# A change to a kernel

A Trainium2 kernel in Tile for eight cores. Each change is traced through the code before it is run; then its result is given, and at the end why.

## The inputs

From the reference program:

~~~python
kernel_name = 'mk_conv_seq_d2_conv_nchw512_r2_c874f6'
~~~

The reference program's inputs, by name, type and shape, before any split over the cores:

~~~text
x: bfloat16 [4, 256, 32, 32]
L0_conv_gn_w: bfloat16 [256]
L0_conv_gn_b: bfloat16 [256]
L0_conv_wq: bfloat16 [256, 256]
L0_conv_bq: bfloat16 [256]
L0_conv_wk: bfloat16 [256, 256]
L0_conv_bk: bfloat16 [256]
L0_conv_wv: bfloat16 [256, 256]
L0_conv_bv: bfloat16 [256]
L0_conv_wo: bfloat16 [256, 256]
L0_conv_bo: bfloat16 [256]
L1_conv_wb: bfloat16 [32, 256]
L1_conv_bb: bfloat16 [32]
L1_conv_wc: bfloat16 [32, 256]
L1_conv_bc: bfloat16 [32]
L1_conv_wd: bfloat16 [256, 256]
L1_conv_bd: bfloat16 [256]
L1_conv_alpha: bfloat16 [1]
L1_conv_beta: bfloat16 [1]
~~~

## The kernel

This version passes the check below.

~~~python
import numpy as np
import ml_dtypes
import concourse.tile as tile
from concourse import bass, mybir
from concourse.libnrt import PhysicalAddress, get_dma_mask_from_physical, logical_to_physical_core_id
BF = mybir.dt.bfloat16
F32 = mybir.dt.float32
AF = mybir.ActivationFunctionType
ALU = mybir.AluOpType
AX = mybir.AxisListType
ET = mybir.EngineType
EPS = 1e-5
def input_shard_spec():
    return {"x": (("core_a", "core_b"), None, None, None)}
def _phys(arm, rank):
    base = arm.logical - arm.logical % 8
    p = logical_to_physical_core_id(base + rank, arm.node_id_4, trn_type="TRN2")
    return PhysicalAddress.from_phys(p, node_id=arm.node_id_4), p
def kernel(tc, ins, outs):
    nc = tc.nc
    PE, ACT, DVE, POOL, SP = nc.tensor, nc.scalar, nc.vector, nc.gpsimd, nc.sync
    cst_np = np.concatenate(
        [np.eye(128), np.kron(np.eye(16), np.ones((8, 8))) / 8.0, (np.arange(128) % 64 == 32)[:, None] * np.ones((1, 2))],
        axis=1,
    ).astype(ml_dtypes.bfloat16)
    cst_d = nc.inline_tensor(cst_np, name="cst_c")
    with (
        tc.sbuf_pool(name="w", bufs=1) as wp,
        tc.sbuf_pool(name="work", bufs=2) as kp,
        tc.psum_pool(name="ps", bufs=2) as pp,
        tc.manual_schedule(engines={ET.PE, ET.Activation, ET.DVE, ET.SP, ET.Pool}),
    ):
        body(tc, nc, ins, outs[0], cst_d, wp, kp, pp, PE, ACT, DVE, POOL, SP)
def body(tc, nc, ins, out, cst_d, wp, kp, pp, PE, ACT, DVE, POOL, SP):
    def W(shape, dt, name):
        return wp.tile(list(shape), dt, name=name)
    def psT(shape=(128, 1024), dt=BF):
        return pp.tile(list(shape), dt, name="T", tag="T")
    def psO(shape=(128, 512), dt=F32):
        return pp.tile(list(shape), dt, name="O", tag="O")
    def psS():
        return pp.tile([128, 1024], F32, name="S", tag="S")
    x_sb = W([128, 2, 1024], BF, "x_sb")
    fcx = [W([128, 4, 128], BF, "fcx0"), W([128, 4, 128], BF, "fcx1")]
    fdx = [W([128, 4, 514], BF, "fdx0"), W([128, 4, 514], BF, "fdx1")]
    x1T = fdx[0][:, :, 258:514]
    x1To = fdx[1][:, :, 258:514]
    gA = W([128, 8, 2, 256], BF, "gA")
    gB = W([128, 8, 2, 256], BF, "gB")
    attT = W([128, 2, 2, 128], BF, "attT")
    cc_cm = tc.collective(
        replica_groups=[list(range(8))],
        shared_outs=[fcx[1][:], fdx[1][:], attT[:], gA[:], gB[:]],
        sems=18,
    )
    cc = cc_cm.__enter__()
    warm = W([128, 512], BF, "warm")
    DVE.memset(warm[:], 0.0)
    ACT.preload_act_table_set("natural_log_exp_and_others")
    xv = ins["x"][0].rearrange("(t p) h w -> p t (h w)", p=128)
    for t in range(2):
        for hh in range(2):
            SP.dma_start(out=x_sb[:, t, hh * 512 : hh * 512 + 512], in_=xv[:, t, hh * 512 : hh * 512 + 512])
    def wload(eng, name):
        t = W([128, 2, 256], BF, name)
        eng.dma_start(out=t[:], in_=ins[name][:, :].rearrange("(t p) c -> p t c", p=128))
        return t
    def row(ap):
        return ap.rearrange("(t p) -> t p", t=1)
    wk = wload(SP, "L0_conv_wk")
    wq = wload(SP, "L0_conv_wq")
    cst = W([128, 258], BF, "cst")
    SP.dma_start(out=cst[:], in_=cst_d[:, :])
    eye = cst[:, 0:128]
    va = W([6, 128], BF, "va")
    for i, n in enumerate(["L0_conv_gn_w", "L0_conv_gn_b", "L0_conv_bq"]):
        POOL.dma_start(out=va[2 * i : 2 * i + 2, :], in_=ins[n][:].rearrange("(t p) -> t p", p=128))
    vb = W([5, 128], BF, "vb")
    POOL.memset(vb[:], 0.0)
    POOL.dma_start(out=vb[0:1, 0:32], in_=row(ins["L1_conv_bb"][:]))
    for i, n in enumerate(["L0_conv_bv", "L1_conv_bd"]):
        POOL.dma_start(out=vb[2 * i + 1 : 2 * i + 3, :], in_=ins[n][:].rearrange("(t p) -> t p", p=128))
    wo = wload(SP, "L0_conv_wo")
    wv = wload(SP, "L0_conv_wv")
    bo_row = W([1, 256], BF, "bo_row")
    ab = W([1, 2], BF, "ab")
    SP.dma_start(out=bo_row[:], in_=row(ins["L0_conv_bo"][:]))
    SP.dma_start(out=ab[:, 0:1], in_=row(ins["L1_conv_alpha"][:]))
    SP.dma_start(out=ab[:, 1:2], in_=row(ins["L1_conv_beta"][:]))
    wd = wload(SP, "L1_conv_wd")
    wbc = W([64, 256], BF, "wbc")
    SP.dma_start(out=wbc[0:32, :], in_=ins["L1_conv_wb"][:, :])
    SP.dma_start(out=wbc[32:64, :], in_=ins["L1_conv_wc"][:, :])
    halfv = DVE.partition_id() % 2
    halfp = POOL.partition_id() % 2
    halft = PE.partition_id() % 2
    ones = W([1, 128], BF, "ones")
    DVE.memset(ones[:], 1.0)
    POOL.memset(fdx[0][:, :, 256:258], 1.0)
    wbT = W([128, 2, 2, 128], BF, "wbT")
    nmx = W([128, 4, 128], BF, "nmx")
    ind = W([128, 1], F32, "ind")
    ws = psS()
    for _ in range(8):
        PE.matmul(ws[:, 0:512], lhsT=warm[:, 0:128], rhs=warm[:], start=True, stop=True)
    grp = W([128, 128], F32, "grp")
    st = W([128, 4, 6], F32, "st")
    m0 = W([128, 2], F32, "m0")
    mv = W([128, 2, 2], F32, "mv")
    sa = W([128, 2], F32, "sa")
    junk = W([128, 512], BF, "junk")
    xT = W([128, 8, 256], BF, "xT")
    def sqm(m):
        DVE.scalar_tensor_tensor(out=m[:, 1:2], in0=m[:, 0:1], scalar=m[:, 0:1], in1=m[:, 1:2], op0=ALU.mult, op1=ALU.add)
    DVE.bn_stats(out=st[:, 0, :], in_=x_sb[:, 0, 0:512])
    ACT.activation(out=junk[:], in_=x_sb[:, 0, 512:1024], func=AF.Copy, scale=1.0 / 1024, accum_out=sa[:, 0:1])
    ACT.activation(out=junk[:], in_=x_sb[:, 0, 512:1024], func=AF.Square, scale=1.0 / 32, accum_out=sa[:, 1:2])
    DVE.bn_stats(out=st[:, 2, :], in_=x_sb[:, 1, 0:512])
    DVE.bn_aggr(out=m0[:], in_=st[:, 0, :])
    DVE.bn_stats(out=st[:, 3, :], in_=x_sb[:, 1, 512:1024])
    sqm(m0[:])
    DVE.bn_aggr(out=mv[:, 1, :], in_=st[:, 2:4, :].rearrange("p a b -> p (a b)"))
    DVE.scalar_tensor_tensor(out=mv[:, 0, :], in0=m0[:], scalar=0.5, in1=sa[:], op0=ALU.mult, op1=ALU.add)
    sqm(mv[:, 1, :])
    ACT.copy(out=grp[:], in_=cst[:, 128:256])
    MT = W([128, 2, 256], BF, "MT")
    MTs = [W([128, 256], BF, "MTs0"), W([128, 256], BF, "MTs1")]
    mps = psS()[:].rearrange("p (a b) -> p a b", a=2)
    for t in range(2):
        for o in range(2):
            PE.matmul(mps[:, t, 0:256], lhsT=wq[:, o, t * 128 : t * 128 + 128], rhs=wk[:, o, :], start=o == 0, stop=o == 1)
    ACT.mul(out=MT[:], in_=mps[:, :, 0:256], mul=1.0 / 16.0)
    gps = psO((128, 8))
    g4 = gps[:, 0:4].rearrange("p (a b) -> p a b", b=2)
    PE.matmul(gps[:, 0:4], lhsT=grp[:], rhs=mv[:].rearrange("p a b -> p (a b)"), start=True, stop=True)
    vps = psT((128, 16))
    PE.transpose(vps[:, 0:6], va[:], eye[0:6, 0:6])
    xtp = [psT(), None]
    def xtr(t):
        for b in range(8):
            PE.transpose(xtp[t][:, b * 128 : b * 128 + 128], x_sb[:, t, b * 128 : b * 128 + 128], eye)
    xtr(0)
    def wtr(w, tp):
        for o in range(2):
            for t in range(2):
                PE.transpose(tp[:, t, o * 128 : o * 128 + 128], w[:, o, t * 128 : t * 128 + 128], eye)
    wop = psO((128, 2, 256), BF)
    wtr(wo, wop)
    gm = W([128, 2], F32, "gm")
    var = W([128, 2], F32, "var")
    nm2 = W([128, 2], F32, "nm2")
    lv = W([128, 2], F32, "lv")
    rstd = W([128, 2], F32, "rstd")
    vc = W([128, 6], F32, "vc")
    vd = W([128, 5], F32, "vd")
    gw16 = W([128, 2], F32, "gw16")
    bq16 = W([128, 2], BF, "bq16")
    gbb = W([128, 2], BF, "gbb")
    DVE.tensor_copy(out=gm[:], in_=g4[:, :, 0])
    DVE.tensor_scalar(out=gw16[:], in0=vps[:, 0:2], scalar1=1.0 / 16, scalar2=None, op0=ALU.mult)
    DVE.scalar_tensor_tensor(out=nm2[:], in0=gm[:], scalar=-1.0, in1=gm[:], op0=ALU.mult, op1=ALU.mult)
    DVE.tensor_scalar(out=bq16[:], in0=vps[:, 4:6], scalar1=1.0 / 16, scalar2=None, op0=ALU.mult)
    DVE.scalar_tensor_tensor(out=var[:], in0=g4[:, :, 1], scalar=EPS, in1=nm2[:], op0=ALU.add, op1=ALU.add)
    DVE.tensor_copy(out=gbb[:], in_=vps[:, 2:4])
    DVE.tensor_copy(out=vc[:], in_=vps[:, 0:6])
    im = ACT.mul(out=MTs[0][:], in_=mps[:, 0, 0:256], mul=gw16[:, 0:1])
    ACT.activation(out=lv[:], in_=var[:], func=AF.Ln)
    ACT.activation(out=rstd[:], in_=lv[:], func=AF.Exp, scale=-0.5)
    im2 = DVE.tensor_scalar(out=MTs[1][:], in0=mps[:, 1, 0:256], scalar1=gw16[:, 1:2], scalar2=None, op0=ALU.mult)
    tc.declare_no_dep(im2.ins, im.ins, reason="separate PSUM banks")
    for t in range(2):
        cs = slice(t * 128, t * 128 + 128)
        for o in range(2):
            PE.matmul(gps[:, 4 + t : 5 + t], lhsT=wk[:, o, cs], rhs=bq16[:, o : o + 1], start=o == 0, stop=False)
        for o in range(2):
            PE.matmul(gps[:, 4 + t : 5 + t], lhsT=MT[:, o, cs], rhs=gbb[:, o : o + 1], start=False, stop=o == 1)
    POOL.tensor_copy(out=vb[0:1, 64:96], in_=vb[0:1, 0:32])
    POOL.memset(wbT[:], 0.0)
    POOL.memset(nmx[:], 0.0)
    POOL.tensor_copy(out=ind[:], in_=cst[:, 256:257])
    PE.transpose(vps[:, 6:11], vb[:], eye[0:5, 0:5])
    uw = W([128, 2], F32, "uw")
    DVE.tensor_copy(out=uw[:], in_=gps[:, 4:6])
    DVE.tensor_copy(out=vd[:], in_=vps[:, 6:11])
    xtp[1] = psT()
    xtr(1)
    woT = W([128, 2, 256], BF, "woT")
    ACT.copy(out=woT[:], in_=wop[:])
    z = W([128, 2, 512], BF, "z")
    def mkz(b):
        for t in range(2):
            DVE.tensor_scalar(
                out=z[:, t, b * 256 : b * 256 + 256], in0=x_sb[:, t, bass.ds(halfv * 512 + b * 256, 256)],
                scalar1=gm[:, t : t + 1], scalar2=rstd[:, t : t + 1], op0=ALU.subtract, op1=ALU.mult,
            )
    mkz(0)
    s = W([128, 2], F32, "s")
    us = W([128, 2], F32, "us")
    DVE.tensor_tensor(out=s[:], in0=rstd[:], in1=vc[:, 0:2], op=ALU.mult)
    DVE.tensor_tensor(out=us[:], in0=uw[:], in1=s[:], op=ALU.mult)
    u = [W([128, 512], BF, "u0"), W([128, 512], BF, "u1")]
    def mku(b):
        qs = slice(b * 256, b * 256 + 256)
        ups = [psO((128, 256)), psO((128, 256))]
        for k in range(2):
            for t in range(2):
                PE.matmul(ups[t][:], lhsT=MTs[k][:, t * 128 : t * 128 + 128], rhs=z[:, k, qs], start=k == 0, stop=k == 1)
        ACT.activation(out=u[0][:, qs], in_=ups[0][:], func=AF.Identity, scale=s[:, 0:1], bias=us[:, 0:1])
        DVE.tensor_scalar(out=u[1][:, qs], in0=ups[1][:], scalar1=uw[:, 1:2], scalar2=s[:, 1:2], op0=ALU.add, op1=ALU.mult)
    mku(0)
    mkz(1)
    M2 = W([128, 2, 256], BF, "M2")
    M2s = W([128, 2, 256], BF, "M2s")
    ps = psS()[:, 0:512].rearrange("p (a b) -> p a b", a=2)
    for t in range(2):
        for m in range(2):
            PE.matmul(ps[:, t, :], lhsT=wv[:, m, t * 128 : t * 128 + 128], rhs=woT[:, m, :], start=m == 0, stop=m == 1)
    ACT.copy(out=M2[:], in_=ps)
    for t in range(2):
        ACT.mul(out=M2s[:, t, :], in_=ps[:, t, :], mul=s[:, t : t + 1])
    tb = W([128, 2], F32, "tb")
    tbc = W([128, 4, 128], BF, "tbc")
    POOL.tensor_tensor(out=tb[:], in0=gm[:], in1=s[:], op=ALU.mult)
    POOL.tensor_tensor(out=tb[:], in0=vc[:, 2:4], in1=tb[:], op=ALU.subtract)
    for t in range(2):
        POOL.tensor_copy(out=tbc[:, t, :], in_=tb[:, t : t + 1].to_broadcast([128, 128]))
    for t in range(2):
        POOL.tensor_copy(out=tbc[:, 2 + t, :], in_=vd[:, 1 + t : 2 + t].to_broadcast([128, 128]))
    S = [None] * 4
    nm = [None] * 4
    P = [None] * 4
    l = [None] * 4
    r = [None] * 4
    pt = [None] * 4
    y0 = [None] * 4
    nh = [None] * 4
    fps = [None] * 4
    def sS(i, split=False):
        S[i] = psS()
        q = slice(i * 128, i * 128 + 128)
        if split:
            nh[i] = kp.tile([128, 3], F32, name="nh", bufs=4)
        for hh in range(2):
            ks = slice(hh * 512, hh * 512 + 512)
            for t in range(2):
                im = PE.matmul(S[i][:, ks], lhsT=u[t][:, q], rhs=x_sb[:, t, ks], start=t == 0, stop=t == 1)
                if split and hh:
                    tc.declare_no_dep(im.ins, ir.ins, reason="separate PSUM banks")
            if split:
                ir = DVE.tensor_reduce(out=nh[i][:, hh : hh + 1], in_=S[i][:, ks], axis=AX.X, op=ALU.max, negate=True)
        if split:
            mnh(i)
    def mx(i):
        nm[i] = kp.tile([128, 1], F32, name="nm", bufs=4)
        DVE.tensor_reduce(out=nm[i][:], in_=S[i][:], axis=AX.X, op=ALU.max, negate=True)
    def mnh(i):
        nm[i] = kp.tile([128, 1], F32, name="nm", bufs=4)
        DVE.tensor_tensor(out=nm[i][:], in0=nh[i][:, 0:1], in1=nh[i][:, 1:2], op=ALU.min)
    def ex(i):
        P[i] = kp.tile([128, 1024], BF, name="P")
        l[i] = kp.tile([128, 1], F32, name="l", bufs=4)
        ACT.activation(out=P[i][:], in_=S[i][:], func=AF.Exp, bias=nm[i][:, 0:1], accum_out=l[i][:])
    def rc(i):
        r[i] = kp.tile([128, 1], F32, name="r", bufs=4)
        DVE.reciprocal(out=r[i][:], in_=l[i][:])
    def sT(i):
        tp = psT()
        for j in range(8):
            PE.transpose(tp[:, j * 128 : j * 128 + 128], P[i][:, j * 128 : j * 128 + 128], eye)
        p2 = kp.tile([128, 1024], BF, name="pt")
        DVE.tensor_copy(out=p2[:], in_=tp[:])
        pt[i] = [p2[:, j * 128 : j * 128 + 128] for j in range(8)]
    def sPV(i, mid=None):
        o = psO((128, 2, 128))
        for ct in range(2):
            if ct and mid:
                mid()
            for j in range(8):
                PE.matmul(o[:, ct, :], lhsT=xT[:, j, ct * 128 : ct * 128 + 128], rhs=pt[i][j], start=j == 0, stop=j == 7)
        y0[i] = kp.tile([128, 2, 128], BF, name="y0")
        ACT.copy(out=y0[i][:], in_=o[:])
    def sX(i):
        o = psO((128, 256))
        for ct in range(2):
            PE.matmul(o[:], lhsT=y0[i][:, ct, :], rhs=M2s[:, ct, :], start=ct == 0, stop=ct == 1)
        DVE.scalar_tensor_tensor(out=x1T[:, i, :], in0=o[:], scalar=r[i][:, 0:1], in1=xres[:, i, :], op0=ALU.mult, op1=ALU.add)
    x1 = W([128, 2, 512], BF, "x1")
    fb = W([128, 512], BF, "fb")
    def sTr(i):
        tp = psT((128, 2, 128))
        for t in range(2):
            PE.transpose(tp[:, t, :], x1T[:, i, t * 128 : t * 128 + 128], eye)
        (DVE.tensor_copy if i % 2 else ACT.copy)(out=x1[:, :, i * 128 : i * 128 + 128], in_=tp[:])
    def sF(i):
        if i < 2:
            o = psS()
            fps[i] = [o[:, 0:128], o[:, 128:256], o[:, 512:768]]
        elif i == 2:
            o = psO()
            fps[i] = [o[:, 0:128], o[:, 128:256], o[:, 256:512]]
        else:
            o = psT((128, 512), F32)
            fps[i] = [psO((128, 128))[:], o[:, 128:256], o[:, 256:512]]
    def fmm(i, ks):
        q = slice(i * 128, i * 128 + 128)
        for k in ks:
            for t in range(2):
                if k < 2:
                    PE.matmul(fps[i][k], lhsT=wbT[:, t, 1 - k], rhs=x1[:, t, q], start=t == 0, stop=t == 1)
                else:
                    PE.matmul(fps[i][2], lhsT=x1[:, t, q], rhs=wdT[:, t, :], start=t == 0, stop=t == 1)
    evds = []
    def evc(i, eng=ACT):
        if eng is ACT:
            ACT.activation(out=fcx[0][:, i, :], in_=fps[i][0], func=AF.Identity, bias=ind[:, 0:1])
        else:
            DVE.tensor_scalar(out=fcx[0][:, i, :], in0=fps[i][0], scalar1=ind[:, 0:1], scalar2=None, op0=ALU.add)
    def evd(i):
        evds.append(ACT.copy(out=fdx[0][:, i, 0:256], in_=fps[i][2]))
    def evb(i, eng=ACT):
        dst = fb[:, i * 128 : i * 128 + 128]
        if eng is DVE:
            im = DVE.tensor_scalar(out=dst, in0=fps[i][1], scalar1=vd[:, 0:1], scalar2=None, op0=ALU.add)
            tc.declare_no_dep(im.ins, evds[i].ins, reason="separate PSUM banks")
        else:
            ACT.activation(out=dst, in_=fps[i][1], func=AF.Identity, bias=vd[:, 0:1])
    sS(0, True)
    ACT.copy(out=xT[:, :, 0:128], in_=xtp[0][:].rearrange("p (a b) -> p a b", b=128))
    mku(1)
    DVE.tensor_copy(out=xT[:, :, 128:256], in_=xtp[1][:].rearrange("p (a b) -> p a b", b=128))
    sS(1)
    ex(0)
    mx(1)
    c2p = psO((128, 260))
    PE.matmul(c2p[:, 256:258], lhsT=ones[:], rhs=ab[:], start=True, stop=True)
    PE.matmul(c2p[:, 0:256], lhsT=ones[:], rhs=bo_row[:], start=True, stop=False)
    for m in range(2):
        PE.matmul(c2p[:, 0:256], lhsT=tbc[:, 2 + m, :], rhs=woT[:, m, :], start=False, stop=False)
    for m in range(2):
        PE.matmul(c2p[:, 0:256], lhsT=tbc[:, m, :], rhs=M2[:, m, :], start=False, stop=m == 1)
    c2c = W([128, 260], F32, "c2c")
    abv = c2c[:, 256:258]
    ACT.copy(out=c2c[:, 0:258], in_=c2p[:, 0:258])
    abd = W([128, 2], F32, "abd")
    POOL.tensor_scalar(out=abd[:], in0=vd[:, 3:5], scalar1=abv[:, 0:1], scalar2=None, op0=ALU.mult)
    xres = W([128, 4, 256], F32, "xres")
    for i in range(4):
        POOL.tensor_tensor(out=xres[:, i, :], in0=xT[:, bass.ds(halfp * 4 + i, 1), :].rearrange("p a b -> p (a b)"), in1=c2c[:, 0:256], op=ALU.add)
    wdT = W([128, 2, 256], BF, "wdT")
    wdp = psO((128, 2, 256), BF)
    wtr(wd, wdp)
    rc(0)
    DVE.tensor_scalar(out=wdT[:], in0=wdp[:], scalar1=abv[:, 0:1], scalar2=None, op0=ALU.mult)
    sT(0)
    ex(1)
    sS(2)
    mx(2)
    rc(1)
    tp = psO((128, 2, 64), BF)
    for t in range(2):
        PE.transpose(tp[:, t, :], wbc[:, t * 128 : t * 128 + 128], eye[0:64, 0:64])
    for t in range(2):
        DVE.tensor_copy(
            out=wbT[:, t].rearrange("p a (r k) -> p a r k", r=2)[:, :, :, 0:32],
            in_=tp[:, t, :].rearrange("p (a r k) -> p a r k", a=2, r=1).to_broadcast([128, 2, 2, 32]),
        )
    sT(1)
    sS(3)
    ex(2)
    mx(3)
    rc(2)
    sPV(0)
    sT(2)
    sX(0)
    ex(3)
    rc(3)
    sPV(1)
    sTr(0)
    sT(3)
    sX(1)
    sPV(2)
    sPV(3, lambda: sX(2))
    sTr(1)
    sF(0)
    fmm(0, (0, 1, 2))
    evc(0)
    evd(0)
    sX(3)
    evb(0, DVE)
    sTr(2)
    sF(1)
    fmm(1, (0, 1, 2))
    evc(1)
    evb(1)
    evd(1)
    sTr(3)
    sF(2)
    fmm(2, (0, 1, 2))
    evc(2)
    evb(2)
    evd(2)
    sF(3)
    fmm(3, (0,))
    evc(3, DVE)
    A = psO((128, 256))
    def attn(k, i, first=False, last=False):
        PE.matmul(A[:], lhsT=fdx[k][:, i, bass.ds(halft * 128 + 258, 128)], rhs=fdx[k][:, i, 258:514], start=first, stop=last)
    S[0], S[1] = psS(), psS()
    nodep = []
    mt = [None]
    def s1(dst, i, hh, k0, k1, g):
        q = slice(i * 128, i * 128 + 128)
        rows = slice(64 * g, 64 * g + 64)
        return PE.matmul(dst, lhsT=fb[rows, q], rhs=fcx[hh][rows, k0:k1, :], start=True, stop=True, tile_position=(64 * g, 0))
    def s1h(i, hh, e):
        c = hh * 512 + e * 256
        return s1(S[i][:, c : c + 256], i, hh, 2 * e, 2 * e + 2, hh)
    def mxh(i, e, src, ax=AX.X):
        if e == 0:
            nh[i] = kp.tile([128, 3], F32, name="nh", bufs=4)
        return DVE.tensor_reduce(out=nh[i][:, e : e + 1], in_=src, axis=ax, op=ALU.max, negate=True)
    sq = {}
    def evs(i, e, src):
        sq[i, e] = kp.tile([128, 512], BF, name="sq", bufs=4)
        ACT.copy(out=sq[i, e][:], in_=src)
    def mxs(i, e):
        if e == 0:
            nh[i] = kp.tile([128, 3], F32, name="nh", bufs=4)
        jk = kp.tile([128, 512], BF, name="jk")
        DVE.tensor_scalar(
            out=jk[:], in0=sq[i, e][:], scalar1=-1.0, scalar2=3.0e38, op0=ALU.mult, op1=ALU.min, accum_out=nh[i][:, e : e + 1]
        )
    def mn2(i):
        DVE.tensor_tensor(out=nh[i][:, 0:1], in0=nh[i][:, 0:1], in1=nh[i][:, 2:3], op=ALU.min)
    def mnx(i):
        a, b = [nh[i][:, k : k + 1].rearrange("p (a b) -> p a b", b=1).to_broadcast([128, 2, 1]) for k in range(2)]
        DVE.tensor_tensor(out=nmx[:, i].rearrange("p (a b) -> p a b", b=64)[:, :, 32:33], in0=a, in1=b, op=ALU.min)
    def mtr(i):
        PE.transpose(mt[0][:, i, :], nmx[:, i, :], eye)
    def fbrow(i):
        q = slice(i * 128, i * 128 + 128)
        DVE.tensor_tensor(out=fb[:, q], in0=mt[0][:, i, :], in1=fb[:, q], op=ALU.add)
    def st(i):
        S[i] = S[i] if i < 2 else psS()
        q = slice(i * 128, i * 128 + 128)
        for k in range(4):
            for hh in range(2):
                rows = slice(64 * hh, 64 * hh + 64)
                PE.matmul(S[i][:, hh * 512 + k * 128 : hh * 512 + k * 128 + 128], lhsT=fcx[hh][rows, k, :], rhs=fb[rows, q], start=True, stop=True, tile_position=(64 * hh, 0))
    def expt(i, n):
        pt[i] = kp.tile([128, 1024], BF, name="pq", bufs=4)
        w = 1024 // n
        for h in range(n):
            ACT.activation(out=pt[i][:, h * w : h * w + w], in_=S[i][:, h * w : h * w + w], func=AF.Exp)
    G = [None] * 4
    def pv(i, j0=0, j1=8):
        if j0 == 0 and G[i] is None:
            G[i] = psT((128, 512), F32)[:] if i < 2 else psO()[:] if i == 2 else psS()[:, 0:512]
        for j in range(j0, j1):
            PE.matmul(G[i][:, 0:257], lhsT=pt[i][:, j * 128 : j * 128 + 128], rhs=fdx[j // 4][:, j % 4, 0:257], start=j == 0, stop=j == 7)
    for i in range(2):
        s1h(i, 0, 0)
    fmm(3, (1, 2))
    evd(3)
    evb(3)
    for i in range(2):
        nodep.append(mxh(i, 0, S[i][:, 0:256]))
    for arm in tc.SwitchCoreId([ET.Pool], n=256):
        rank = arm.logical % 8
        pa, p = _phys(arm, rank ^ 1)
        mask = get_dma_mask_from_physical(arm.pa.phys, p)
        for k, i in ((0, 0), (0, 1), (1, 0), (1, 1), (0, 2), (0, 3), (1, 2), (1, 3)):
            ex_t = (fcx, fdx)[k]
            cc.remote_dma(ex_t[1][:, i, :], ex_t[0][:, i, :], remote_sem=cc.sems[2 if k else i // 2], pid=pa.pnc, routing_id=pa.rid, dma_engine_mask=mask)
    for i in range(2):
        cc.wait_inc(cc.sems[i], 32, acquire=[fcx[1][:, 2 * i : 2 * i + 2, :]])
    cc.wait_inc(cc.sems[2], 64, acquire=[fdx[1][:]])
    for i in range(2):
        im = s1h(i, 1, 0)
        tc.declare_no_dep(im.ins, nodep[i].ins, reason="separate PSUM banks")
    for i in range(2):
        mxh(i, 2, S[i][:, 512:768])
        if i:
            mn2(0)
    S2 = [psT((128, 512), F32), psT((128, 512), F32)]
    for h in range(2):
        s1(S2[0][:, h * 256 : h * 256 + 256], 2, h, 0, 2, 0)
    evs(2, 0, S2[0][:])
    for i in range(4):
        attn(0, i, first=i == 0)
    for i in range(2):
        for hh in range(2):
            s1h(i, hh, 1)
    for h in range(2):
        s1(S2[1][:, h * 256 : h * 256 + 256], 2, h, 2, 4, 1)
    evs(2, 1, S2[1][:])
    S3 = psT((128, 512), F32)
    s1(S3[:], 3, 0, 0, 4, 0)
    evs(3, 0, S3[:])
    for i in range(4):
        attn(1, i, last=i == 3)
    x2 = W([128, 2, 512], F32, "x2")
    for g in range(2):
        for t in range(2):
            POOL.tensor_scalar(
                out=x2[:, t, g * 256 : g * 256 + 256], in0=x1[:, t, g * 256 : g * 256 + 256],
                scalar1=2.0, scalar2=abd[:, t : t + 1], op0=ALU.mult, op1=ALU.add,
            )
    E = W([128, 256], BF, "E")
    En = W([128, 256], BF, "En")
    la = W([128, 1], F32, "la")
    ra = W([128, 1], F32, "ra")
    mn = W([128, 1], F32, "mn")
    y = [None] * 4
    oT = [None] * 4
    def attx(i):
        t = psO((128, 256)) if i == 0 else psS() if i == 3 else psT((128, 256), F32)
        oT[i] = t[:, 0:256].rearrange("p (a b) -> p a b", a=2)
        for t in range(2):
            for dt in range(2):
                PE.matmul(
                    oT[i][:, t, :], lhsT=attT[:, t, dt, :],
                    rhs=x1[:, dt, i * 128 : i * 128 + 128], start=t == 0 and dt == 0, stop=False,
                )
    def mky(i):
        r[i] = kp.tile([128, 1], F32, name="r", bufs=4)
        y[i] = kp.tile([128, 256], BF, name="y", bufs=4)
        DVE.reciprocal(out=r[i][:], in_=G[i][:, 256:257])
        DVE.tensor_scalar(out=y[i][:], in0=G[i][:, 0:256], scalar1=r[i][:, 0:1], scalar2=None, op0=ALU.mult)
    def otr(i):
        for t in range(2):
            PE.matmul(oT[i][:, t, :], lhsT=y[i][:, t * 128 : t * 128 + 128], rhs=eye, start=False, stop=t == 1)
    def evo(i):
        h = slice((i % 2) * 128, (i % 2) * 128 + 128)
        DVE.scalar_tensor_tensor(
            out=(gA, gB)[i // 2][:, 0, :, h], in0=oT[i], scalar=1.0,
            in1=x2[:, :, i * 128 : i * 128 + 128], op0=ALU.mult, op1=ALU.add,
        )
    def late(i):
        return S[i][:].rearrange("p (h e n) -> p e h n", h=2, e=2)[:, 1]
    mxh(0, 1, late(0), AX.XY)
    mn2(1)
    mnx(0)
    mt[0] = psO((128, 4, 128), BF)
    mtr(0)
    mxh(1, 1, late(1), AX.XY)
    S[0] = psS()
    S[1] = psS()
    def dummy(t, n):
        for _ in range(n):
            PE.matmul(t[:, 0:512], lhsT=warm[:, 0:128], rhs=warm[:], start=True, stop=True)
    S3 = psT((128, 512), F32)
    s1(S3[:], 3, 1, 0, 4, 1)
    evs(3, 1, S3[:])
    fbrow(0)
    mnx(1)
    st(0)
    expt(0, 1)
    mtr(1)
    mxs(2, 0)
    mxs(2, 1)
    fbrow(1)
    mnx(2)
    dummy(S[1], 1)
    st(1)
    expt(1, 1)
    mtr(2)
    mxs(3, 0)
    DVE.tensor_reduce(out=mn[:], in_=A[:], axis=AX.X, op=ALU.min)
    ACT.activation(out=E[:], in_=A[:], func=AF.Exp, bias=mn[:, 0:1], scale=-1.0, accum_out=la[:])
    fbrow(2)
    mxs(3, 1)
    G[0] = psT((128, 512), F32)[:]
    dummy(G[0], 1)
    pv(0, 0, 4)
    mnx(3)
    mtr(3)
    st(2)
    expt(2, 1)
    fbrow(3)
    pv(0, 4, 8)
    DVE.reciprocal(out=ra[:], in_=la[:])
    DVE.tensor_scalar(out=En[:], in0=E[:], scalar1=ra[:, 0:1], scalar2=abv[:, 1:2], op0=ALU.mult, op1=ALU.mult)
    tp = psO((128, 2, 128), BF)
    for t in range(2):
        PE.transpose(tp[:, t, :], En[:, t * 128 : t * 128 + 128], eye)
    st(3)
    expt(3, 2)
    DVE.tensor_copy(out=attT[:, bass.ds(halfv, 1)], in_=tp[:].rearrange("p (u t) c -> p u t c", u=1))
    for arm in tc.SwitchCoreId([ET.Pool], n=256):
        rank = arm.logical % 8
        pa, p = _phys(arm, rank ^ 1)
        mask = get_dma_mask_from_physical(arm.pa.phys, p)
        cc.remote_dma(attT[:, rank % 2], attT[:, rank % 2], remote_sem=cc.sems[17], pid=pa.pnc, routing_id=pa.rid, dma_engine_mask=mask)
    cc.wait_inc(cc.sems[17], 16, acquire=[attT[:]])
    mky(0)
    pv(1)
    mky(1)
    attx(0)
    attx(1)
    otr(0)
    evo(0)
    pv(2, 0, 3)
    otr(1)
    evo(1)
    pv(2, 3, 8)
    mky(2)
    attx(2)
    pv(3, 0, 4)
    otr(2)
    evo(2)
    pv(3, 4, 8)
    mky(3)
    attx(3)
    otr(3)
    evo(3)
    ov = out[:, :, :, :].rearrange("b (t p) (f g h) w -> p t b f g (h w)", p=128, f=2, g=2)
    for arm in tc.SwitchCoreId([ET.Pool, ET.SP, ET.Activation], n=256):
        rank = arm.logical % 8
        if rank:
            pa, p = _phys(arm, 0)
            mask = get_dma_mask_from_physical(arm.pa.phys, p)
            for k, gt in enumerate([gA, gB]):
                cc.remote_dma(gt[:, rank], gt[:, 0], remote_sem=cc.sems[2 + 7 * k + rank], pid=pa.pnc, routing_id=pa.rid, dma_engine_mask=mask)
        else:
            n = 0
            for k, gt in enumerate([gA, gB]):
                for rr in (0, 1, 2, 4, 5, 6, 3, 7):
                    if rr:
                        inc = bin(get_dma_mask_from_physical(_phys(arm, rr)[1], arm.pa.phys)).count("1")
                        cc.wait_inc(cc.sems[2 + 7 * k + rr], inc, acquire=[gt[:, rr]])
                    (SP, ACT)[n % 2].dma_start(out=ov[:, :, rr // 2, rr % 2, k], in_=gt[:, rr])
                    n += 1
    cc_cm.__exit__(None, None, None)
~~~

## The check

Each version is built for the chip and then run in the instruction-level simulator with its race detector on. The run must end, and the outputs must be finite and agree with the reference within bounds. A version can fail by a data race, a semaphore race, a deadlock, NaN or inf, wrong values, a read of memory that it has not written, or a refusal by the build. The simulator fills memory that was never written with NaN and refuses most reads of bytes that still belong to an earlier tile. Tile gives a tile its slot at its first write; tiles of one tag take their slots in the order in which the code first writes them, while other ready work may be reordered; a deadlock over slots is found when the kernel is built. The race detector takes semaphore waits and drains, with what follows from them, as order. Queue order serves between TensorE's matmuls and transposes, except in the row-tile case below; on another engine it does not order a compute instruction's write after an earlier compute instruction's read, whatever the distance. It also counts as data races, when nothing orders them, two engines on one PSUM bank and 32-partition quadrant, reads included; two matmuls from different row tiles of one tiling mode into one bank and quadrant; and two Pool instructions in which different Q7 cores both read or both write the same 16 partitions, the cores being counted from each operand's start partition. A wait on an engine's compute instruction covers its earlier compute instructions. Most reads of SBUF or PSUM bytes last written under another tensor's name are refused, padding included.

## Change 1, to the kernel above

~~~diff
--- before.py
+++ after.py
@@ -75,33 +75,32 @@
     va = W([6, 128], BF, "va")
     for i, n in enumerate(["L0_conv_gn_w", "L0_conv_gn_b", "L0_conv_bq"]):
         POOL.dma_start(out=va[2 * i : 2 * i + 2, :], in_=ins[n][:].rearrange("(t p) -> t p", p=128))
-    vb = W([5, 128], BF, "vb")
+    vb = W([7, 128], BF, "vb")
     POOL.memset(vb[:], 0.0)
-    POOL.dma_start(out=vb[0:1, 0:32], in_=row(ins["L1_conv_bb"][:]))
-    for i, n in enumerate(["L0_conv_bv", "L1_conv_bd"]):
+    for i, n in enumerate(["L0_conv_bv", "L0_conv_bo", "L1_conv_bd"]):
         POOL.dma_start(out=vb[2 * i + 1 : 2 * i + 3, :], in_=ins[n][:].rearrange("(t p) -> t p", p=128))
     wo = wload(SP, "L0_conv_wo")
     wv = wload(SP, "L0_conv_wv")
-    bo_row = W([1, 256], BF, "bo_row")
-    ab = W([1, 2], BF, "ab")
-    SP.dma_start(out=bo_row[:], in_=row(ins["L0_conv_bo"][:]))
-    SP.dma_start(out=ab[:, 0:1], in_=row(ins["L1_conv_alpha"][:]))
-    SP.dma_start(out=ab[:, 1:2], in_=row(ins["L1_conv_beta"][:]))
     wd = wload(SP, "L1_conv_wd")
     wbc = W([64, 256], BF, "wbc")
     SP.dma_start(out=wbc[0:32, :], in_=ins["L1_conv_wb"][:, :])
     SP.dma_start(out=wbc[32:64, :], in_=ins["L1_conv_wc"][:, :])
+    ab = W([128, 2], BF, "ab")
+    for g in range(2):
+        SP.dma_start(out=vb[0:1, 64 * g : 64 * g + 32], in_=row(ins["L1_conv_bb"][:]))
+    SP.dma_start(out=ab[:, 0:1], in_=ins["L1_conv_alpha"][:].partition_broadcast(128))
+    SP.dma_start(out=ab[:, 1:2], in_=ins["L1_conv_beta"][:].partition_broadcast(128))
     halfv = DVE.partition_id() % 2
     halfp = POOL.partition_id() % 2
     halft = PE.partition_id() % 2
-    ones = W([1, 128], BF, "ones")
-    DVE.memset(ones[:], 1.0)
+    mhalf = W([128, 2], F32, "mhalf")
+    POOL.memset(mhalf[:], -0.5)
     POOL.memset(fdx[0][:, :, 256:258], 1.0)
     wbT = W([128, 2, 2, 128], BF, "wbT")
     nmx = W([128, 4, 128], BF, "nmx")
     ind = W([128, 1], F32, "ind")
     ws = psS()
-    for _ in range(8):
+    for _ in range(6):
         PE.matmul(ws[:, 0:512], lhsT=warm[:, 0:128], rhs=warm[:], start=True, stop=True)
     grp = W([128, 128], F32, "grp")
     st = W([128, 4, 6], F32, "st")
@@ -116,76 +115,58 @@
     ACT.activation(out=junk[:], in_=x_sb[:, 0, 512:1024], func=AF.Copy, scale=1.0 / 1024, accum_out=sa[:, 0:1])
     ACT.activation(out=junk[:], in_=x_sb[:, 0, 512:1024], func=AF.Square, scale=1.0 / 32, accum_out=sa[:, 1:2])
     DVE.bn_stats(out=st[:, 2, :], in_=x_sb[:, 1, 0:512])
+    DVE.bn_stats(out=st[:, 3, :], in_=x_sb[:, 1, 512:1024])
+    DVE.bn_aggr(out=mv[:, 1, :], in_=st[:, 2:4, :].rearrange("p a b -> p (a b)"))
     DVE.bn_aggr(out=m0[:], in_=st[:, 0, :])
-    DVE.bn_stats(out=st[:, 3, :], in_=x_sb[:, 1, 512:1024])
+    sqm(mv[:, 1, :])
     sqm(m0[:])
-    DVE.bn_aggr(out=mv[:, 1, :], in_=st[:, 2:4, :].rearrange("p a b -> p (a b)"))
     DVE.scalar_tensor_tensor(out=mv[:, 0, :], in0=m0[:], scalar=0.5, in1=sa[:], op0=ALU.mult, op1=ALU.add)
-    sqm(mv[:, 1, :])
     ACT.copy(out=grp[:], in_=cst[:, 128:256])
     MT = W([128, 2, 256], BF, "MT")
     MTs = [W([128, 256], BF, "MTs0"), W([128, 256], BF, "MTs1")]
     mps = psS()[:].rearrange("p (a b) -> p a b", a=2)
-    for t in range(2):
+    gps = psO((128, 8))
+    g4 = gps[:, 0:4].rearrange("p (a b) -> p a b", b=2)
+    vps = psT((128, 16))
+    xtp = [psT(), None]
+    def mmt(t):
         for o in range(2):
             PE.matmul(mps[:, t, 0:256], lhsT=wq[:, o, t * 128 : t * 128 + 128], rhs=wk[:, o, :], start=o == 0, stop=o == 1)
-    ACT.mul(out=MT[:], in_=mps[:, :, 0:256], mul=1.0 / 16.0)
-    gps = psO((128, 8))
-    g4 = gps[:, 0:4].rearrange("p (a b) -> p a b", b=2)
-    PE.matmul(gps[:, 0:4], lhsT=grp[:], rhs=mv[:].rearrange("p a b -> p (a b)"), start=True, stop=True)
-    vps = psT((128, 16))
-    PE.transpose(vps[:, 0:6], va[:], eye[0:6, 0:6])
-    xtp = [psT(), None]
     def xtr(t):
         for b in range(8):
             PE.transpose(xtp[t][:, b * 128 : b * 128 + 128], x_sb[:, t, b * 128 : b * 128 + 128], eye)
-    xtr(0)
     def wtr(w, tp):
         for o in range(2):
             for t in range(2):
                 PE.transpose(tp[:, t, o * 128 : o * 128 + 128], w[:, o, t * 128 : t * 128 + 128], eye)
+    mmt(0)
+    PE.matmul(gps[:, 0:4], lhsT=grp[:], rhs=mv[:].rearrange("p a b -> p (a b)"), start=True, stop=True)
+    mmt(1)
+    PE.transpose(vps[:, 0:6], va[:], eye[0:6, 0:6])
+    xtr(0)
     wop = psO((128, 2, 256), BF)
     wtr(wo, wop)
+    ACT.mul(out=MT[:], in_=mps[:, :, 0:256], mul=1.0 / 16.0)
     gm = W([128, 2], F32, "gm")
     var = W([128, 2], F32, "var")
     nm2 = W([128, 2], F32, "nm2")
-    lv = W([128, 2], F32, "lv")
     rstd = W([128, 2], F32, "rstd")
     vc = W([128, 6], F32, "vc")
-    vd = W([128, 5], F32, "vd")
+    vd = W([128, 7], F32, "vd")
     gw16 = W([128, 2], F32, "gw16")
     bq16 = W([128, 2], BF, "bq16")
     gbb = W([128, 2], BF, "gbb")
     DVE.tensor_copy(out=gm[:], in_=g4[:, :, 0])
+    DVE.scalar_tensor_tensor(out=nm2[:], in0=gm[:], scalar=-1.0, in1=gm[:], op0=ALU.mult, op1=ALU.mult)
+    DVE.scalar_tensor_tensor(out=var[:], in0=g4[:, :, 1], scalar=EPS, in1=nm2[:], op0=ALU.add, op1=ALU.add)
+    POOL.tensor_tensor(out=rstd[:], in0=var[:], in1=mhalf[:], op=ALU.pow)
     DVE.tensor_scalar(out=gw16[:], in0=vps[:, 0:2], scalar1=1.0 / 16, scalar2=None, op0=ALU.mult)
-    DVE.scalar_tensor_tensor(out=nm2[:], in0=gm[:], scalar=-1.0, in1=gm[:], op0=ALU.mult, op1=ALU.mult)
     DVE.tensor_scalar(out=bq16[:], in0=vps[:, 4:6], scalar1=1.0 / 16, scalar2=None, op0=ALU.mult)
-    DVE.scalar_tensor_tensor(out=var[:], in0=g4[:, :, 1], scalar=EPS, in1=nm2[:], op0=ALU.add, op1=ALU.add)
     DVE.tensor_copy(out=gbb[:], in_=vps[:, 2:4])
     DVE.tensor_copy(out=vc[:], in_=vps[:, 0:6])
     im = ACT.mul(out=MTs[0][:], in_=mps[:, 0, 0:256], mul=gw16[:, 0:1])
-    ACT.activation(out=lv[:], in_=var[:], func=AF.Ln)
-    ACT.activation(out=rstd[:], in_=lv[:], func=AF.Exp, scale=-0.5)
     im2 = DVE.tensor_scalar(out=MTs[1][:], in0=mps[:, 1, 0:256], scalar1=gw16[:, 1:2], scalar2=None, op0=ALU.mult)
     tc.declare_no_dep(im2.ins, im.ins, reason="separate PSUM banks")
-    for t in range(2):
-        cs = slice(t * 128, t * 128 + 128)
-        for o in range(2):
-            PE.matmul(gps[:, 4 + t : 5 + t], lhsT=wk[:, o, cs], rhs=bq16[:, o : o + 1], start=o == 0, stop=False)
-        for o in range(2):
-            PE.matmul(gps[:, 4 + t : 5 + t], lhsT=MT[:, o, cs], rhs=gbb[:, o : o + 1], start=False, stop=o == 1)
-    POOL.tensor_copy(out=vb[0:1, 64:96], in_=vb[0:1, 0:32])
-    POOL.memset(wbT[:], 0.0)
-    POOL.memset(nmx[:], 0.0)
-    POOL.tensor_copy(out=ind[:], in_=cst[:, 256:257])
-    PE.transpose(vps[:, 6:11], vb[:], eye[0:5, 0:5])
-    uw = W([128, 2], F32, "uw")
-    DVE.tensor_copy(out=uw[:], in_=gps[:, 4:6])
-    DVE.tensor_copy(out=vd[:], in_=vps[:, 6:11])
-    xtp[1] = psT()
-    xtr(1)
-    woT = W([128, 2, 256], BF, "woT")
-    ACT.copy(out=woT[:], in_=wop[:])
     z = W([128, 2, 512], BF, "z")
     def mkz(b):
         for t in range(2):
@@ -194,38 +175,53 @@
                 scalar1=gm[:, t : t + 1], scalar2=rstd[:, t : t + 1], op0=ALU.subtract, op1=ALU.mult,
             )
     mkz(0)
+    woT = W([128, 2, 256], BF, "woT")
+    ACT.copy(out=woT[:], in_=wop[:])
+    for t in range(2):
+        cs = slice(t * 128, t * 128 + 128)
+        for o in range(2):
+            PE.matmul(gps[:, 4 + t : 5 + t], lhsT=wk[:, o, cs], rhs=bq16[:, o : o + 1], start=o == 0, stop=False)
+        for o in range(2):
+            PE.matmul(gps[:, 4 + t : 5 + t], lhsT=MT[:, o, cs], rhs=gbb[:, o : o + 1], start=False, stop=o == 1)
+    uw = W([128, 2], F32, "uw")
     s = W([128, 2], F32, "s")
     us = W([128, 2], F32, "us")
     DVE.tensor_tensor(out=s[:], in0=rstd[:], in1=vc[:, 0:2], op=ALU.mult)
+    DVE.tensor_copy(out=uw[:], in_=gps[:, 4:6])
     DVE.tensor_tensor(out=us[:], in0=uw[:], in1=s[:], op=ALU.mult)
     u = [W([128, 512], BF, "u0"), W([128, 512], BF, "u1")]
-    def mku(b):
-        qs = slice(b * 256, b * 256 + 256)
+    def umm(b):
         ups = [psO((128, 256)), psO((128, 256))]
         for k in range(2):
             for t in range(2):
-                PE.matmul(ups[t][:], lhsT=MTs[k][:, t * 128 : t * 128 + 128], rhs=z[:, k, qs], start=k == 0, stop=k == 1)
+                PE.matmul(ups[t][:], lhsT=MTs[k][:, t * 128 : t * 128 + 128], rhs=z[:, k, b * 256 : b * 256 + 256], start=k == 0, stop=k == 1)
+        return ups
+    def uev(b, ups):
+        qs = slice(b * 256, b * 256 + 256)
         ACT.activation(out=u[0][:, qs], in_=ups[0][:], func=AF.Identity, scale=s[:, 0:1], bias=us[:, 0:1])
         DVE.tensor_scalar(out=u[1][:, qs], in0=ups[1][:], scalar1=uw[:, 1:2], scalar2=s[:, 1:2], op0=ALU.add, op1=ALU.mult)
-    mku(0)
+    uev(0, umm(0))
     mkz(1)
     M2 = W([128, 2, 256], BF, "M2")
+    M2f = W([128, 2, 256], F32, "M2f")
     M2s = W([128, 2, 256], BF, "M2s")
     ps = psS()[:, 0:512].rearrange("p (a b) -> p a b", a=2)
     for t in range(2):
         for m in range(2):
             PE.matmul(ps[:, t, :], lhsT=wv[:, m, t * 128 : t * 128 + 128], rhs=woT[:, m, :], start=m == 0, stop=m == 1)
-    ACT.copy(out=M2[:], in_=ps)
+    ACT.copy(out=M2f[:], in_=ps)
+    xtp[1] = psT()
+    xtr(1)
+    tb = W([128, 2], F32, "tb")
+    tbb = W([128, 2], BF, "tbb")
+    POOL.tensor_tensor(out=tb[:], in0=gm[:], in1=s[:], op=ALU.mult)
+    POOL.tensor_tensor(out=tbb[:], in0=vc[:, 2:4], in1=tb[:], op=ALU.subtract)
+    POOL.tensor_copy(out=M2[:], in_=M2f[:])
     for t in range(2):
-        ACT.mul(out=M2s[:, t, :], in_=ps[:, t, :], mul=s[:, t : t + 1])
-    tb = W([128, 2], F32, "tb")
-    tbc = W([128, 4, 128], BF, "tbc")
-    POOL.tensor_tensor(out=tb[:], in0=gm[:], in1=s[:], op=ALU.mult)
-    POOL.tensor_tensor(out=tb[:], in0=vc[:, 2:4], in1=tb[:], op=ALU.subtract)
-    for t in range(2):
-        POOL.tensor_copy(out=tbc[:, t, :], in_=tb[:, t : t + 1].to_broadcast([128, 128]))
-    for t in range(2):
-        POOL.tensor_copy(out=tbc[:, 2 + t, :], in_=vd[:, 1 + t : 2 + t].to_broadcast([128, 128]))
+        POOL.tensor_scalar(out=M2s[:, t, :], in0=M2f[:, t, :], scalar1=s[:, t : t + 1], scalar2=None, op0=ALU.mult)
+    abv = W([128, 2], F32, "abv")
+    POOL.tensor_copy(out=abv[:], in_=ab[:])
+    POOL.memset(wbT[:], 0.0)
     S = [None] * 4
     nm = [None] * 4
     P = [None] * 4
@@ -326,43 +322,50 @@
             ACT.activation(out=dst, in_=fps[i][1], func=AF.Identity, bias=vd[:, 0:1])
     sS(0, True)
     ACT.copy(out=xT[:, :, 0:128], in_=xtp[0][:].rearrange("p (a b) -> p a b", b=128))
-    mku(1)
-    DVE.tensor_copy(out=xT[:, :, 128:256], in_=xtp[1][:].rearrange("p (a b) -> p a b", b=128))
+    ups = umm(1)
+    uev(1, ups)
     sS(1)
     ex(0)
+    wt = psO((128, 1024), BF)
+    wtr(wd, wt[:, 0:512].rearrange("p (a b) -> p a b", a=2))
+    for t in range(2):
+        PE.transpose(wt[:, 512 + t * 64 : 576 + t * 64], wbc[:, t * 128 : t * 128 + 128], eye[0:64, 0:64])
+    PE.transpose(wt[:, 640:647], vb[:], eye[0:7, 0:7])
+    vdb = W([128, 4], BF, "vdb")
+    DVE.tensor_copy(out=vdb[:], in_=wt[:, 641:645])
+    DVE.tensor_copy(out=vd[:], in_=wt[:, 640:647])
+    DVE.tensor_copy(out=xT[:, :, 128:256], in_=xtp[1][:].rearrange("p (a b) -> p a b", b=128))
     mx(1)
-    c2p = psO((128, 260))
-    PE.matmul(c2p[:, 256:258], lhsT=ones[:], rhs=ab[:], start=True, stop=True)
-    PE.matmul(c2p[:, 0:256], lhsT=ones[:], rhs=bo_row[:], start=True, stop=False)
+    c2p = psO((128, 256))
+    def bc(ap):
+        return ap.to_broadcast([128, 128])
     for m in range(2):
-        PE.matmul(c2p[:, 0:256], lhsT=tbc[:, 2 + m, :], rhs=woT[:, m, :], start=False, stop=False)
+        PE.matmul(c2p[:], lhsT=bc(vdb[:, m : m + 1]), rhs=woT[:, m, :], start=m == 0, stop=False)
     for m in range(2):
-        PE.matmul(c2p[:, 0:256], lhsT=tbc[:, m, :], rhs=M2[:, m, :], start=False, stop=m == 1)
-    c2c = W([128, 260], F32, "c2c")
-    abv = c2c[:, 256:258]
-    ACT.copy(out=c2c[:, 0:258], in_=c2p[:, 0:258])
+        PE.matmul(c2p[:], lhsT=bc(tbb[:, m : m + 1]), rhs=M2[:, m, :], start=False, stop=False)
+    for m in range(2):
+        PE.matmul(c2p[:, m * 128 : m * 128 + 128], lhsT=bc(vdb[:, 2 + m : 3 + m]), rhs=eye, start=False, stop=m == 1)
+    c2c = W([128, 256], F32, "c2c")
+    ACT.copy(out=c2c[:], in_=c2p[:])
     abd = W([128, 2], F32, "abd")
-    POOL.tensor_scalar(out=abd[:], in0=vd[:, 3:5], scalar1=abv[:, 0:1], scalar2=None, op0=ALU.mult)
+    POOL.tensor_scalar(out=abd[:], in0=vd[:, 5:7], scalar1=abv[:, 0:1], scalar2=None, op0=ALU.mult)
     xres = W([128, 4, 256], F32, "xres")
     for i in range(4):
-        POOL.tensor_tensor(out=xres[:, i, :], in0=xT[:, bass.ds(halfp * 4 + i, 1), :].rearrange("p a b -> p (a b)"), in1=c2c[:, 0:256], op=ALU.add)
+        POOL.tensor_tensor(out=xres[:, i, :], in0=xT[:, bass.ds(halfp * 4 + i, 1), :].rearrange("p a b -> p (a b)"), in1=c2c[:], op=ALU.add)
+    POOL.memset(nmx[:], 0.0)
+    POOL.tensor_copy(out=ind[:], in_=cst[:, 256:257])
     wdT = W([128, 2, 256], BF, "wdT")
-    wdp = psO((128, 2, 256), BF)
-    wtr(wd, wdp)
     rc(0)
-    DVE.tensor_scalar(out=wdT[:], in0=wdp[:], scalar1=abv[:, 0:1], scalar2=None, op0=ALU.mult)
     sT(0)
     ex(1)
     sS(2)
     mx(2)
     rc(1)
-    tp = psO((128, 2, 64), BF)
-    for t in range(2):
-        PE.transpose(tp[:, t, :], wbc[:, t * 128 : t * 128 + 128], eye[0:64, 0:64])
+    DVE.tensor_scalar(out=wdT[:].rearrange("p a b -> p (a b)"), in0=wt[:, 0:512], scalar1=abv[:, 0:1], scalar2=None, op0=ALU.mult)
     for t in range(2):
         DVE.tensor_copy(
             out=wbT[:, t].rearrange("p a (r k) -> p a r k", r=2)[:, :, :, 0:32],
-            in_=tp[:, t, :].rearrange("p (a r k) -> p a r k", a=2, r=1).to_broadcast([128, 2, 2, 32]),
+            in_=wt[:, 512 + t * 64 : 576 + t * 64].rearrange("p (a r k) -> p a r k", a=2, r=1).to_broadcast([128, 2, 2, 32]),
         )
     sT(1)
     sS(3)
~~~

### Trace

1. The diff, in order.
- `vb` grows to [7,128] and gains `L0_conv_bo`; `bo_row` and `ones` go; `ab` becomes [128,2], filled by broadcast DMAs; SP writes `L1_conv_bb` twice into `vb` row 0; `mhalf` is new; 6 warm matmuls instead of 8.
- The statistics are reordered; PE order becomes `mmt(0)`, group matmul, `mmt(1)`, `vps`, `xtr(0)`, `wop`. `vps` keeps columns 0:6 only.
- `rstd` comes from a Pool `pow`; `lv` goes. `MT`, `woT`, the `gps[:, 4:6]` matmuls and `xtr(1)` move.
- `mku` splits into `umm` and `uev`. `M2f` is new; `M2`, `M2s`, `tbb`, `abv` are made on Pool. `tbc` goes.
- One O tile `wt` replaces `wdp`, the `wbc` tile and the `vb` part of `vps`. `vdb` is new. `c2p` uses broadcast stationaries. `nmx` and `ind` fills move later; `wdT` is evacuated later.

2. Do the `vb` rows line up with their readers? The loop writes rows `2*i+1 : 2*i+3`: i=0 gives bv in 1,2; i=1 bo in 3,4; i=2 bd in 5,6. Row 0 gets bb at columns 0:32 (g=0) and 64:96 (g=1), the rest being zero from `POOL.memset(vb[:], 0.0)`. After `PE.transpose(wt[:, 640:647], vb[:], eye[0:7, 0:7])`, column 640 is bb, 641-642 bv, 643-644 bo, 645-646 bd. `vdb` takes 641:645, so vdb 0,1 = bv and 2,3 = bo. `abd` reads `vd[:, 5:7]`, which is bd; `evb` reads `vd[:, 0:1]`, bb on partitions 0-31 and 64-95, as its two row groups need. The SP DMAs overlap the memset's bytes, and Tile orders that write after write. The indices agree.

3. Is the packed `wt` tile legal? Its 1024 bf16 are 2048 bytes, one bank. Parts: wd 0:512, wbc 512:576 and 576:640, vb 640:647. The Trainium skill's PSUM page says a 2-byte transpose writes pairs, and an odd count zeroes the half-word after the last element: seven from the even column 640 zero column 647. Nothing reads 647, and every other part has an even count and an even start. Such a transpose clears the bank's bits, but no accumulation lives there. `DVE.tensor_copy(out=vdb[:], in_=wt[:, 641:645])` starts at byte 1282, a multiple of the element size, which suffices for a read. Contraction heights are 128, 64 and 7, all from partition 0, so no two different row tiles of one mode meet. Only PE writes the bank and only DVE reads it. No conflict follows.

4. Do the O slots deadlock (two of them)? First writes in order: gps, wop, ups0(0), ups1(0), ups0(1), ups1(1), wt, c2p, sPV(0), sX(0).
- The pair ups0(0) and ups1(0) waits for gps, last read by the `uw` copy. That needs the PE matmuls on `gps[:, 4:6]`, which precede `umm(0)` on PE. The pair also waits for the `woT` copy, which precedes `uev(0)` on ACT.
- The next pair waits for `uev(0)`, placed before `sS(0, True)`. `umm(1)` needs `mkz(1)`, before the split reduces on DVE.
- wt waits for ACT's `uev(1)`, which precedes `ex(0)`; c2p waits for DVE's `uev(1)`.
- sPV(0) waits for `ACT.copy(out=c2c[:], in_=c2p[:])`, before `ex(1)`. sX(0) waits for the `wdT` and `wbT` copies, before `sT(1)` on DVE, and they need only `wt`, `abv` and the `wbT` memset.
All waits point backwards. From sPV(0) onward the sequence is unchanged.

5. T and S slots. T: vps, xtp[0], xtp[1], sT(0), sT(1). xtp[1] waits for the `vc` copy, earlier on DVE. sT(0) waits for ACT's `xT` copy, before `uev(1)`. sT(1) waits for DVE's `xT` copy, which now follows `vd`; that needs `wt`, which PE issues before c2p and sT(0). S: ws, mps, ps, S[0], S[1]. S[0] waits for MT, MTs0, MTs1; S[1] waits for the `M2f` copy, ahead of `ex(0)`. No cycle.

6. Can Pool close a cycle with the others? Pool order: fills, `rstd`, `tb`, `tbb`, `M2`, `M2s`, `abv`, `wbT` fill, `abd`, `xres`, `nmx`, `ind`. `rstd` needs `var`, whose DVE instruction comes before `mkz(0)`. `M2` needs `M2f`, from the `ps` matmuls ahead of `sS(0)` on PE. c2p needs `M2`, `tbb`, `vdb`; `xres` needs `c2c` and both `xT` halves, none of which waits for later Pool work. `ind` is first read in `evc(0)`, after sX(1), which itself needs `xres`; `nmx` is first used in `mnx(0)`. Both fills are simply queued behind `xres`.

7. Are the new Pool operands legal? `mhalf`, `var`, `gm`, `s`, `vc`, `M2f`, `ab`, `vd` are all SBUF; no Pool instruction names PSUM, which the skill forbids. Every one starts at partition 0, so the core split is the same for all. `POOL.tensor_tensor(..., op=ALU.pow)` takes two fp32 [128,2] operands; `mhalf` is set to -0.5, and var carries EPS, so the result is finite. Whether Pool implements this op the Trainium skill does not say; a small build risk stays.

8. Is the broadcast stationary right? `bc(vdb[:, m : m + 1])` is [128,128] with a column step of 0. The TensorE page allows fast weight load for column steps from -1,023 to 1,024, so 0 is inside. Values: first pair gives sum over k of bv[k]·woT; the second tbb·M2; the third, with `rhs=eye`, gives out[p, j] = bo[m*128+j] in columns m*128 onward. Each row thus holds bo + woT·bv + M2·tbb, the former sum.

9. Accumulation in c2p: only `start=m == 0` of the first pair clears the bank, then everything adds over set bits. Columns 0:128 never receive their own stop; on the chip the flag `last_mm` behaves as 0x0, so there the sum stands. In gps the two later starts clear bits only, after the mean columns are complete; each column group finishes before the next one starts.

10. PSUM pairs on two engines. `mps` is read by `MT` (ACT, both banks), `im` (ACT, t=0) and `im2` (DVE, t=1). Does the exempted edge leave `im2` against `MT`? `declare_no_dep` names only `im` and `im2`; the edge from `MT` on the same bank is not named. The order of accesses to this tensor, PE writes, MT, im, im2, is kept, so Tile still has that edge to emit. `ps` now has one reader, ACT, and c2p one, ACT.

11. Remaining names. `ones`, `bo_row`, `tbc`, `lv`, `mku`, `wdp` have no later uses. `abv` is fp32 [128,2], copied from `ab`; DVE's `En` reads `abv[:, 1:2]`, beta. `ab` columns are each written on 128 partitions by a broadcast source, and a DMA source may repeat. `c2c[:]` is [128,256], matching `xres`. `st[:, 1]` remains unread. `M2s` from fp32 `M2f` times `s` rounds once, as before. The fp32 group sums use the same values after the reorder: `sqm(m0)` still precedes the combination into `mv[:, 0, :]`.

12. Forecast. No ordering, slot, index or value fault was found. The riskiest new access is the step-0 stationary in c2p, closed by the column-step range and the eye product in step 8; the Pool `pow` is the remaining uncertainty. The version is expected to pass.

Verdict before the run: it passes the check (chance of passing: 80 in 100).

### Result

The version passed the check.

## Why change 1 passed

A near version read memory that it had not written, or went out of bounds:

~~~text
concourse.bass_interp.WorkerFailure: Worker process crashed during simulation: 1 (exit code 1), 2 (exit code 1), 3 (exit code 1), 4 (exit code 1), 5 (exit code 1), 6 (exit code 1), 7 (exit code 1), 8 (exit code 1)
Worker 1 raised RuntimeError: Attempt to read data for sbuf tensor xT_177 (id: 35) accessed memory that's partially uninitialized
(The other workers' errors are in this exception's `raised`, and on stderr.)
~~~

From that version to this one:

~~~diff
--- before.py
+++ after.py
@@ -335,4 +335,5 @@
     DVE.tensor_copy(out=vdb[:], in_=wt[:, 641:645])
     DVE.tensor_copy(out=vd[:], in_=wt[:, 640:647])
+    DVE.tensor_copy(out=xT[:, :, 128:256], in_=xtp[1][:].rearrange("p (a b) -> p a b", b=128))
     mx(1)
     c2p = psO((128, 256))
@@ -354,5 +355,4 @@
     POOL.memset(nmx[:], 0.0)
     POOL.tensor_copy(out=ind[:], in_=cst[:, 256:257])
-    DVE.tensor_copy(out=xT[:, :, 128:256], in_=xtp[1][:].rearrange("p (a b) -> p a b", b=128))
     wdT = W([128, 2, 256], BF, "wdT")
     rc(0)
~~~

The change moves the write of the second half of `xT` to a later place on DVE; the Pool `xres` adds read that half, as they did before the change. The tile is filled in two parts: ACT writes columns 0:128 from `xtp[0]`, and `DVE.tensor_copy(out=xT[:, :, 128:256], in_=xtp[1][:]...)` writes columns 128:256. The `xres` loop reads all 256 columns, `xT[:, bass.ds(halfp * 4 + i, 1), :]`.

Tile records a read's dependency on writes already traced. In the passing version the DVE copy stands after the `vd` copy and before `mx(1)`, so it is traced before the `xres` loop, and Pool waits for it.

In the near version the same copy stood after `POOL.tensor_copy(out=ind[:], in_=cst[:, 256:257])`, hence after the loop. The four Pool adds then had no earlier writer for columns 128:256 to wait for. The message names it: a read of `xT_177` was "partially uninitialized", which fits one half written and the other not. It does not name the instruction, but only the `xres` adds and `sPV` read `xT`, and `sPV(0)` comes after the copy in both versions, so the reader is an `xres` add.

The deciding rule comes from the code's order and the message: the write must be traced before the read.

The trace in hindsight. The forecast was right. Step 6 touched the deciding point, but only in passing: "none of which waits for later Pool work" treats `c2c` and the `xT` halves as inputs to a deadlock check, and the trace never says that the `xT` copy precedes the `xres` loop in the code. Step 5 places that copy after `vd`, which is correct. Step 11 checked new names, not this moved write.

Step 12's "The riskiest new access is the step-0 stationary in c2p" is a judgement of risk; it passes over the moved `xT` write, which is where the near version failed. The pass settles for this check the `pow` doubt of step 7, which was left as a guess, and the broadcast stationary of step 8; neither is settled for the chip.

To carry over. When a change moves one of several partial writes of a tile, check that it still stands in the code before the first read covering that part, on whatever engine the read runs.
